# A change to a kernel

A Trainium2 kernel in raw Bass. Each change is traced through the code before it is run; then its result is given, and at the end why.

## The inputs

From the reference program:

~~~python
kernel_name = 'mk_perceiver_d1_seqx_r2_b34f76'
~~~

The reference program's inputs, by name, type and shape:

~~~text
x: float32 [1, 512, 512]
ctx_1024: float32 [1, 8192, 512]
mask_Bx1xSxS_ik0: int32 [1, 1, 512, 512]
mask_Bx1x1xS2_if1: int32 [1, 1, 1, 8192]
L0_xattn_sa_wq: float32 [512, 512]
L0_xattn_sa_bq: float32 [512]
L0_xattn_sa_wk: float32 [512, 512]
L0_xattn_sa_bk: float32 [512]
L0_xattn_sa_wv: float32 [512, 512]
L0_xattn_sa_bv: float32 [512]
L0_xattn_sa_wo: float32 [512, 512]
L0_xattn_sa_bo: float32 [512]
L0_xattn_ca_wq: float32 [512, 512]
L0_xattn_ca_bq: float32 [512]
L0_xattn_ca_wk: float32 [512, 512]
L0_xattn_ca_bk: float32 [512]
L0_xattn_ca_wv: float32 [512, 512]
L0_xattn_ca_bv: float32 [512]
L0_xattn_ca_wo: float32 [512, 512]
L0_xattn_ca_bo: float32 [512]
L0_xattn_ffn_w1: float32 [512, 2048]
L0_xattn_ffn_b1: float32 [2048]
L0_xattn_ffn_w2: float32 [2048, 512]
L0_xattn_ffn_b2: float32 [512]
L0_xattn_ln1_g: float32 [512]
L0_xattn_ln1_b: float32 [512]
L0_xattn_ln2_g: float32 [512]
L0_xattn_ln2_b: float32 [512]
L0_xattn_ln3_g: float32 [512]
L0_xattn_ln3_b: float32 [512]
L0_attn_Wq: float32 [512, 512]
L0_attn_Wkv: float32 [1024, 512]
L0_attn_Wo: float32 [512, 512]
L0_ffn_w_q: float32 [1024, 512]
L0_ffn_w_k: float32 [256, 512]
L0_ffn_w_v: float32 [256, 512]
L0_ffn_w_o: float32 [512, 1024]
L0_ffn_g1: float32 [512]
L0_ffn_g2: float32 [512]
L0_ffn_w_gate: float32 [8, 512]
L0_ffn_w1: float32 [8, 1792, 512]
L0_ffn_w3: float32 [8, 1792, 512]
L0_ffn_w2: float32 [8, 512, 1792]
~~~

## The kernel

This version passes the check below. Parts that the changes do not touch are left out, as marked.

~~~python
import functools
from contextlib import ExitStack
import concourse.bass as bass
from concourse import mybir
F32 = mybir.dt.float32
F32R = mybir.dt.float32r
I32 = mybir.dt.int32
ALU = mybir.AluOpType
ACT = mybir.ActivationFunctionType
AXX = mybir.AxisListType.X
ds = bass.ds
P = 128
T = 512
TT = T // P
# ... lines 15 to 17 left out
DH = D // HEADS
HPG = P // DH
GROUPS = HEADS // HPG
START = 1
KEYS = 256
FF = 2048
QH, KVH, HD = 8, 2, 128
E, FFN = 8, 1792
FT = FFN // P
# ... lines 27 to 34 left out
def wait(eng, sem, value):
    if isinstance(value, int) and value <= 0:
        return
    eng.wait_ge(sem, value)
# ... lines 39 to 45 left out
class Memory:
    def __init__(self, nc, ctx, prefix=""):
        self.nc, self.ctx, self.prefix = nc, ctx, prefix
    def sb(self, name, shape, dtype=F32):
        return self.ctx.enter_context(self.nc.sbuf_tensor(self.prefix + name, shape, dtype))
    def ps(self, name, shape, dtype=F32):
        return self.ctx.enter_context(self.nc.psum_tensor(self.prefix + name, shape, dtype))
    def sem(self, name):
        sem = self.nc.alloc_semaphore(self.prefix + name)
# ... lines 55 to 63 left out
def last(ap, n):
    return ap.unsqueeze(len(ap.shape)).broadcast_to([*ap.shape, n])
class Norm:
# ... lines 67 to 72 left out
    def statistics(self, step, tiles, x, eps, rms=False):
# ... lines 74 to 83 left out
        if rms:
            step(dve.tensor_tensor(tmp, mean, mean, ALU.mult))
# ... lines 86 to 91 left out
        step(dve.tensor_tensor(tmp, r, r, ALU.mult))
        step(dve.tensor_tensor(tmp, tmp, v, ALU.mult))
        step(dve.tensor_scalar(tmp, tmp, -0.5, 1.5, ALU.mult, ALU.add))
        step(dve.tensor_tensor(r, r, tmp, ALU.mult))
# ... lines 96 to 99 left out
    def apply(self, dve, t, y, x, rms=False):
        if rms:
            return dve.tensor_scalar(y[:, t, :], x[:, t, :], self.inverse(t), None, ALU.mult)
        return dve.tensor_scalar(y[:, t, :], x[:, t, :], self.mean(t), self.inverse(t), ALU.subtract, ALU.mult)
# ... lines 104 to 106 left out
    def scalar(self, act, tiles):
        self.scalar_count += 1
        some = slice(tiles[0], tiles[-1] + 1)
# ... lines 110 to 112 left out
class Turn:
# ... lines 114 to 116 left out
    def tensor(self, pe, t, src, ident):
        wait(pe, self.copied, t - 1)
        for c in range(KC):
            ins = pe.transpose(self.banks[t % 2][:, c * P:(c + 1) * P], src[:, t, c * P:(c + 1) * P], ident[:, :])
        ins.then_inc(self.turned, 1)
    def scalar(self, act, t, dst, gain=None, shift=None):
        act.wait_ge(self.turned, t + 1)
        tokens = slice(t * P, (t + 1) * P)
        if gain is None:
            ins = act.activation(dst[:, :, tokens], self.banks[t % 2][:, :].rearrange("p (c q) -> p c q", q=P), ACT.Copy)
        for c in range(KC if gain is not None else 0):
            src, out, scale = self.banks[t % 2][:, c * P:(c + 1) * P], dst[:, c, tokens], gain[:, c:c + 1]
            if shift is None:
                ins = act.activation(out, src, ACT.Copy, scale=scale)
            else:
                ins = act.activation(out, src, ACT.Identity, bias=shift[:, c:c + 1], scale=scale)
        ins.then_inc(self.copied, 1)
def phase_start(nc, g, dram):
    with ExitStack() as ctx:
# ... lines 136 to 140 left out
        dve_step, zeroed, ident_made, normed = m.sem("dve_step"), m.sem("zeroed"), m.sem("ident_made"), m.sem("normed")
        block = ctx.enter_context(nc.Block())
        @block.sync
        def _(sp):
            for t in range(TT):
                sp.dma_start(g["x"][:, t, :], dram["x"][t * P:(t + 1) * P, :]).then_inc(x_loaded[t], 16)
            load_heads(sp, g, dram, "sa", 0)
            sp.dma_start(mask_raw[:, :, :], dram["mask"].rearrange("(t p) k -> p t k", p=P)).then_inc(consts_loaded, 16)
            sp.dma_start(key_raw[:, :], row(dram["key_mask"])).then_inc(consts_loaded, 16)
        @block.gpsimd
        def _(pool):
            pool.memset(g["ident"][:, :], 0.0).then_inc(zeroed, 1)
            pool.memset(g["causal"][:, :, :], 0.0).then_inc(zeroed, 1)
            pool.wait_ge(zeroed, 2)
            pool.affine_select(out=g["ident"][:, :], in_=g["ident"][:, :], compare_op=ALU.not_equal, fill=1.0,
                               base=0, pattern=[[-1, P]], channel_multiplier=1).then_inc(ident_made, 1)
            pool.affine_select(out=g["causal"][:, :, :], in_=g["causal"][:, :, :], compare_op=ALU.is_ge, fill=-BIG,
                               base=0, pattern=[[P, TT], [-1, T]], channel_multiplier=1)
        @block.vector
        def _(dve):
            step = Steps(dve, dve_step)
            for t in range(TT):
                dve.wait_ge(x_loaded[t], 16)
                norm.vector(step, t, g["a"], g["x"], 1e-5).then_inc(normed, 1)
            dve.wait_ge(consts_loaded, 32)
            dve.tensor_scalar(g["mask"][:, :, :], mask_raw[:, :, :], 0.0, -BIG, ALU.is_equal, ALU.mult)
            dve.tensor_scalar(g["key_mask"][:, :], key_raw[:, :], 0.0, -BIG, ALU.is_equal, ALU.mult)
        @block.tensor
        def _(pe):
            pe.wait_ge(ident_made, 1)
            for t in range(TT):
                pe.wait_ge(normed, t + 1)
                turn.tensor(pe, t, g["a"], g["ident"])
        @block.scalar
        def _(act):
            for t in range(TT):
                norm.scalar(act, [t])
                if t >= 1:
                    turn.scalar(act, t - 1, g["aT"])
            turn.scalar(act, TT - 1, g["aT"])
def load_heads(sp, g, dram, name, j, q_used=None, k_used=None):
    w, q_loaded, k_loaded = g["w_heads"], g["q_loaded"][name], g["k_loaded"][name]
    columns = lambda n: dram[f"{name}_{n}"].rearrange("(c p) n -> p c n", p=P)
    first = isinstance(j, int) and j == 0
    if not first:
        sp.wait_ge(q_used, j)
    sp.dma_start(w["q"][:, :, :], columns("wq")[:, :, ds(j * P, P)]).then_inc(q_loaded, 16)
    if not first:
        sp.wait_ge(k_used, j)
    if name == "ca":
        sp.dma_start(w["kv"], columns("wkv")[:, :, ds(j * (2 * P), 2 * P)]).then_inc(k_loaded, 16)
        enc_src = dram["enc"].rearrange("(j h) (c p) n -> p j h c n", h=HPG, p=P)
        for h in range(HPG):
            sp.dma_start(g["enc"][:, h, :, :], enc_src[:, ds(j, 1), h, :, :].squeeze(1)).then_inc(k_loaded, 16)
    else:
        sp.dma_start(w["k"][:, :, :], columns("wk")[:, :, ds(j * P, P)]).then_inc(k_loaded, 16)
    if first and name != "ca":
        sp.dma_start(w["v"][:, :, :], columns("wv")).then_inc(g["v_loaded"][name], 16)
    if first and name != "attn":
        for b, src in (("bq", dram[name + "_bq"]), ("bk", dram[name + "_bk"]), ("bv", row(dram[name + "_bv"]))):
            sp.dma_start(g[b][:, :], src).then_inc(g["bias_loaded"][name], 16)
LAYER_NORM = {"sa": "ln1", "ca": "ln2"}
def load_out(sp, g, dram, name):
    sem = g["out_loaded"][name]
    sp.dma_start(g["w_out"][:, :, :], dram[name + "_wo"].rearrange("(c p) n -> p c n", p=P)).then_inc(sem, 16)
    if name == "attn":
        sp.dma_start(g["gain_cols"][:, :], dram["g1_cols"]).then_inc(sem, 16)
    else:
        ln = LAYER_NORM[name]
        for k, vector in (("bo", name + "_bo"), ("gain", ln + "_g"), ("shift", ln + "_b")):
            sp.dma_start(g[k][:, :], row(dram[vector])).then_inc(sem, 16)
        sp.dma_start(g["gain_cols"][:, :], dram[ln + "_g_cols"]).then_inc(sem, 16)
        sp.dma_start(g["shift_cols"][:, :], dram[ln + "_b_cols"]).then_inc(sem, 16)
# ... lines 214 to 220 stand in the diff
        self.groups, self.N = groups, groups * TT
        self.shifted = m.sb("shifted", [P, self.RING, HPG, T])
        self.least = m.sb("least", [P, self.N * HPG])
# ... lines 224 to 238 stand in the diff
        gr, t = s // TT, s % TT
        n = self.keys(t)
        q = slice(t * P, (t + 1) * P)
        operands = [self.qk(gr, h) for h in range(HPG)]
        if self.narrow:
            wait(pe, self.shifted_ready, HPG * s)
            for part, (a, b) in enumerate(((0, 2), (0, 3), (1, 2))):
                for h, x in enumerate(operands):
                    ins = pe.matmul(self.psS[h][:, 0:n], x[a][:, q], x[b][:, 0:n], start=(part == 0), stop=(part == 2))
                    if part == 2:
                        ins.then_inc(self.scores_ready, 1)
        else:
            for h, x in enumerate(operands):
                wait(pe, self.shifted_ready, HPG * (s - 1) + h + 1)
                for part, (a, b) in enumerate(((0, 2), (0, 3), (1, 2))):
                    ins = pe.matmul(self.psS[h][:, 0:n], x[a][:, q], x[b][:, 0:n], start=(part == 0), stop=(part == 2))
# ... lines 255 to 261 stand in the diff
                                   self.shifted[:, s % self.RING, h, c * P:(c + 1) * P], ident[:, :])
            ins.then_inc(self.turned, 1)
    def tensor_values(self, pe, s):
        gr, t = s // TT, s % TT
        chunks = self.keys(t) // P
# ... lines 267 to 285 stand in the diff
        for h in heads:
            u = HPG * s + h
            dve.wait_ge(self.scores_ready, u + 1)
            wait(dve, self.turned, HPG * (s - self.RING) + h + 1)
            dve.tensor_tensor_reduce(self.shifted[:, s % self.RING, h, 0:n], self.psS[h][:, 0:n],
                                     self.bias(gr, h, t, n), self.scale, HUGE, ALU.add, ALU.min,
                                     self.least[:, u:u + 1]).then_inc(self.shifted_ready, 1)
    def vector_inverse(self, dve, s):
        four = slice(HPG * s, HPG * (s + 1))
        dve.wait_ge(self.exps_done, HPG * (s + 1))
        if self.eps:
            dve.tensor_scalar(self.row_sum[:, four], self.row_sum[:, four], self.eps, None, ALU.add)\
# ... lines 298 to 310 stand in the diff
                self.psT[h % 2][:, 0:chunks * P].rearrange("p (c q) -> p c q", q=P))
    def vector_evacuate(self, dve, s, h):
        dve.wait_ge(self.turned, HPG * s + h + 1)
        wait(dve, self.values_done, s - 1)
        dve.tensor_copy(*self.turned_back(s, h)).then_inc(self.odd_copied, 1)
    def scalar_evacuate(self, act, s, h):
        act.wait_ge(self.turned, HPG * s + h + 1)
        wait(act, self.values_done, s - 1)
        act.activation(*self.turned_back(s, h), ACT.Copy).then_inc(self.even_copied, 1)
    def scalar_exp(self, act, s, heads):
        n = self.keys(s % TT)
        for h in heads:
            u = HPG * s + h
            act.wait_ge(self.shifted_ready, u + 1)
# ... lines 325 to 338 stand in the diff
        if self.live(i):
# ... lines 340 to 348 stand in the diff
            self.vector_shift(dve, i, (0, 1))
        if self.live(i - 1):
            self.vector_inverse(dve, i - 1)
        if self.live(i - self.LAG_TURN):
            self.vector_evacuate(dve, i - self.LAG_TURN, 3)
        if self.live(i):
            self.vector_shift(dve, i, (2, 3))
# ... lines 356 to 372 stand in the diff
    VC = KEYS // P
    with ExitStack() as ctx:
        m = Memory(nc, ctx, name + "_")
        has_bias = name + "_bq" in dram
        w, enc = g["w_heads"], g.get("enc")
        bq, bk, bv = g["bq"], g["bk"], g["bv"]
        q_hi, q_lo, k_hi, k_lo = ((g["hn_hi"][:, 2 * x:2 * x + 2, :] if lo == 0 else g["hn_lo"][:, 2 * x:2 * x + 2, :])
                                  for x in range(2) for lo in range(2))
        if strided:
            kv = m.sb("kv", [P, 2, KEYS])
            v = m.sb("v", [P, 2, HPG, VC, DH])
            v_of = lambda gr, h, c: v[:, gr % 2, h, c, :]
            bias = lambda gr, h, t, n: g["key_mask"][:, (gr * HPG + h) * KEYS:(gr * HPG + h + 1) * KEYS]
        else:
            v_all = m.sb("v_all", [P, TT, D])
            v_of = lambda gr, h, c: v_all[:, c, gr * P + h * DH:gr * P + (h + 1) * DH]
            bias = lambda gr, h, t, n: g["causal" if kind == "causal" else "mask"][:, t, 0:n]
        def head(gr, h):
            rows = slice(h * DH, (h + 1) * DH)
            columns = slice(h % 2 * KEYS, (h % 2 + 1) * KEYS) if strided else slice(0, T)
            b = gr % 2
            return q_hi[rows, b, :], q_lo[rows, b, :], k_hi[rows, b, columns], k_lo[rows, b, columns]
        core = Core(m, GROUPS, head, v_of, bias, (lambda t: (t + 1) * P) if kind == "causal" else (lambda t: keys),
                    DH, lambda gr, t: g["oT"][:, gr, :], -DH ** -0.5, eps)
# ... lines 397 to 401 left out
        k_loads = 1 + (HPG if strided else 0)
        first_k = core.psT[0]
        v_banks = (core.psS[0], core.psS[1], core.psT[1], core.psO[0])
        block = ctx.enter_context(nc.Block())
# ... lines 406 to 408 left out
        def _(sp):
            load_out(sp, g, dram, name)
            for j in range(1, GROUPS):
                load_heads(sp, g, dram, name, j, q_ready, k_ready)
        @block.tensor
        def _(pe):
            def project_q(j):
                pe.wait_ge(q_loaded, 16 * j + 16)
                wait(pe, v_copied if strided else k_lo_done, j)
# ... lines 418 to 420 left out
            def project_k(j, bank):
                pe.wait_ge(k_loaded, 16 * k_loads * (j + 1))
                if bank is psP:
                    pe.wait_ge(q_lo_done, j + 1)
                if strided:
                    for pair in range(2):
                        for c in range(KC):
                            for h in (pair, pair + 2):
                                rows = slice(h // 2 * 2 * DH, (h // 2 + 1) * 2 * DH)
                                ins = pe.matmul(bank[rows, pair * KEYS:(pair + 1) * KEYS],
                                                w["kv"][:, c, h * 2 * DH:(h + 1) * 2 * DH], enc[:, h, c, :],
                                                start=(c == 0), stop=(c == KC - 1))
                else:
                    for c in range(KC):
                        ins = pe.matmul(bank[:, :], w["k"][:, c, :], g["aT"][:, c, :], start=(c == 0), stop=(c == KC - 1))
                ins.then_inc(k_ready, 1)
            def turn_values(j):
# ... lines 438 to 441 left out
                for half in range(2):
                    for c in range(VC):
                        ins = pe.transpose(psP[:, (half * VC + c) * P:(half * VC + c + 1) * P],
                                           kv[:, half, c * P:(c + 1) * P], g["ident"][:, :])
# ... lines 446 to 457 left out
            for i in core.iterations():
                gr, at = place(i)
                if at == 0 and gr < GROUPS:
                    pe.wait_ge(q_lo_done, gr + 1)
                    pe.wait_ge(k_lo_done, gr + 1)
                if i == 0 and not strided:
                    pe.wait_ge(v_copied, TT)
                if at == core.LAG_VALUES and gr < GROUPS and strided:
                    pe.wait_ge(v_copied, gr + 1)
                core.tensor(pe, i, g["ident"])
                if gr + 1 < GROUPS:
                    if at == 0:
                        project_q(gr + 1)
                    if at == 1:
                        project_k(gr + 1, psP)
                    if at == 2 and strided:
                        turn_values(gr + 1)
        @block.scalar
        def _(act):
            def round_q(j):
# ... lines 478 to 481 left out
                else:
                    act.activation(out, psP[:, :], ACT.Copy).then_inc(q_hi_done, 1)
            def round_k(j, bank):
                act.wait_ge(k_ready, j + 1)
                out = k_hi[:, j % 2, :]
                if has_bias:
                    act.activation(out, bank[:, :], ACT.Identity, bias=bk[:, j:j + 1]).then_inc(k_hi_done, 1)
                else:
                    act.activation(out, bank[:, :], ACT.Copy).then_inc(k_hi_done, 1)
                if strided:
                    wait(act, v_ready, j)
                    act.activation(kv[:, :, :].rearrange("p a k -> p (a k)"), bank[:, :], ACT.Copy).then_inc(kv_copied, 1)
            if has_bias:
                act.wait_ge(bias_loaded, 48)
            round_q(0)
            round_k(0, first_k)
            for i in core.iterations():
                gr, at = place(i)
                if gr + 1 < GROUPS:
                    if at == 1:
                        round_q(gr + 1)
# ... lines 503 to 512 stand in the diff
                if has_bias:
                    dve.scalar_tensor_tensor(lo, bank[:, :], b, hi.bitcast(F32), ALU.add, ALU.subtract).then_inc(done, 1)
                else:
                    dve.tensor_tensor(lo, bank[:, :], hi.bitcast(F32), ALU.subtract).then_inc(done, 1)
            def rest_q(j):
                dve.wait_ge(q_hi_done, j + 1)
                rest(q_lo[:, j % 2, :], q_hi[:, j % 2, :], psP, bq[:, j:j + 1], q_lo_done)
            def rest_k(j, bank):
                dve.wait_ge(k_hi_done, j + 1)
                if strided:
                    dve.wait_ge(kv_copied, j + 1)
                rest(k_lo[:, j % 2, :], k_hi[:, j % 2, :], bank, bk[:, j:j + 1], k_lo_done)
            def pick_values(j):
                dve.wait_ge(v_ready, j + 1)
                wait(dve, core.values_done, TT * (j - 1))
# ... lines 528 to 548 left out
            for i in core.iterations():
                gr, at = place(i)
                if gr + 1 < GROUPS:
                    if at == 1:
                        rest_q(gr + 1)
                    if at == 2:
                        rest_k(gr + 1, psP)
                    if at == 3 and strided:
                        pick_values(gr + 1)
                core.vector(dve, i)
def phase_project(nc, g, dram, name, prefetch):
    decoder = name != "attn"
    with ExitStack() as ctx:
# ... lines 562 to 565 left out
        names = "done dve_step pool_step normed begun".split()
        done, dve_step, pool_step, normed, begun = (m.sem(n) for n in names)
        w, loaded = g["w_out"], g["out_loaded"][name]
        block = ctx.enter_context(nc.Block())
        @block.sync
        def _(sp):
            prefetch(sp)
        @block.tensor
        def _(pe):
            pe.wait_ge(loaded, out_loads(name))
            lag = 3 if decoder else TT
            for t in range(TT + lag):
                if t < TT:
                    for c in range(KC):
                        ins = pe.matmul(acc[t][:, :], g["oT"][:, c, t * P:(t + 1) * P], w[:, c, :],
                                        start=(c == 0), stop=(c == KC - 1))
                    ins.then_inc(done, 1)
                if t >= lag:
                    pe.wait_ge(normed, t - lag + 1)
                    turn.tensor(pe, t - lag, normed_x, g["ident"])
        @block.scalar
        def _(act):
            act.wait_ge(loaded, out_loads(name))
            for t in range(TT + 1):
                if t < TT and decoder:
                    norm.scalar(act, [t])
                if t in (0, 2) and not decoder:
                    norm.scalar(act, HALVES[t // 2])
                    norm.scalar(act, HALVES[t // 2])
                if t >= 1:
                    turn.scalar(act, t - 1, g["aT"], g["gain_cols"], g["shift_cols"] if decoder else None)
        @block.vector
        def _(dve):
            step = Steps(dve, dve_step)
            into = g["a"] if decoder else g["x"]
            if decoder:
                dve.wait_ge(loaded, out_loads(name))
                step(dve.tensor_tensor(into[:, :, :], into[:, :, :], middle(g["bo"][:, :], TT), ALU.add))
            for tiles in [[t] for t in range(TT)] if decoder else HALVES:
                for t in tiles:
                    dve.wait_ge(done, t + 1)
                    ins = dve.tensor_tensor(into[:, t, :], into[:, t, :], acc[t][:, :], ALU.add)
                step(ins)
                norm.statistics(step, tiles, into, 1e-6 if decoder else 1e-5)
                if decoder:
                    for t in tiles:
                        norm.apply(dve, t, normed_x, into).then_inc(normed, 1)
                else:
                    for t in tiles:
                        ins = norm.apply(dve, t, g["a"], into)
                    step(ins)
                    norm.statistics(step, tiles, g["a"], 1e-5, rms=True)
                    for t in tiles:
                        norm.apply(dve, t, normed_x, g["a"], rms=True).then_inc(normed, 1)
        @block.gpsimd
        def _(pool):
            step = Steps(pool, pool_step)
            for t in range(TT if decoder else 0):
                pool.wait_ge(normed, t + 1)
                pool.sem_inc(begun, 1)
                step(pool.tensor_tensor(g["a"][:, t, :], normed_x[:, t, :], g["gain"][:, :], ALU.mult))
                step(pool.tensor_tensor(g["a"][:, t, :], g["a"][:, t, :], g["shift"][:, :], ALU.add))
# ... lines 628 to 632 left out
def quantisation_scales(step, s):
    dve = step.eng
    step(dve.tensor_tensor(s[:, SCALE, :], s[:, HI, :], s[:, LO, :], ALU.subtract))
    step(dve.tensor_scalar(s[:, SCALE, :], s[:, SCALE, :], 1e-5, 1.0 / 15.0, ALU.max, ALU.mult))
    step(dve.reciprocal(s[:, INV, :], s[:, SCALE, :]))
    step(dve.tensor_tensor(s[:, BASE, :], s[:, LO, :], s[:, INV, :], ALU.mult))
    step(dve.tensor_scalar(s[:, BASE, :], s[:, BASE, :], -1.0, ROUND, ALU.mult, ALU.add))
# ... lines 640 to 644 left out
        ins = act.activation(out[:, b, :], w[:, b, :], ACT.Relu, bias=s[:, BASE, b:b + 1], scale=s[:, INV, b:b + 1])
# ... lines 646 to 650 left out
        ins = pool.tensor_scalar(w[:, b, :], w[:, b, :], s[:, SHIFT, b:b + 1], s[:, SCALE, b:b + 1], ALU.add, ALU.mult)
# ... lines 652 to 663 left out
def phase_mlp(nc, g, dram):
    N = FF // P
    UNITS = [range(i, min(i + T // P, ATTN_BLK)) for i in range(0, ATTN_BLK, T // P)]
    U = len(UNITS)
    with ExitStack() as ctx:
# ... lines 669 to 690 left out
        block = ctx.enter_context(nc.Block())
        def live(n):
            return not isinstance(n, int) or 0 <= n < N
# ... lines 694 to 702 left out
        def _(sp):
            sp.dma_start(b1[:, :], dram["ffn_b1"]).then_inc(rows_loaded, 16)
            for k, name in (("b2", "ffn_b2"), ("gain", "ln3_g"), ("shift", "ln3_b")):
                sp.dma_start(rows[k][:, :], row(dram[name])).then_inc(rows_loaded, 16)
            load_heads(sp, g, dram, "attn", 0)
            def each(n, f):
                if live(n - 1) and live(n + 1):
                    wait(sp, w2_lo_done, n)
                    load_mlp_tile(sp, g, dram, n + 1, 1 - f, 1)
                if live(n) and live(n + 2):
                    wait(sp, w1_lo_done, n + 1)
                    load_mlp_tile(sp, g, dram, n + 2, f, 0)
                if live(n - 1) and live(n + 1):
                    wait(sp, scaled, n)
                    load_attn_blocks(sp, g, dram, n + 1, 1 - f)
            steps(sp, each)
        @block.gpsimd
        def _(pool):
            pool.memset(zero[:, :], 0.0).then_inc(zeroed, 1)
            def each(n, f):
                if live(n - 2):
                    pool.wait_ge(rounded, n - 1)
                    pool.sem_inc(begun, 1)
                    dequantise_groups(pool, quantised[:, f, :, :], scales[f], range(ATTN_BLK)).then_inc(dequantised, 1)
                if live(n):
                    pool.wait_ge(relu_done, n + 1)
                    wait(pool, out_done, n - 1)
                    pool.sem_inc(begun, 1)
                    pool.tensor_tensor(hT_lo[:, f, :], hT[:, f, :], hT_hi[:, f, :].bitcast(F32), ALU.subtract)\
                        .then_inc(h_split, 1)
            steps(pool, each)
        @block.tensor
        def _(pe):
# ... lines 736 to 738 left out
            def each(n, f):
                if live(n - 3):
                    pe.wait_ge(dequantised, n - 2)
                    wait(pe, blocks_copied, U * (n - 3))
# ... lines 743 to 747 left out
                if live(n):
                    pe.wait_ge(w1_lo_done, n + 1)
                    wait(pe, relu_done, n - 1)
# ... lines 751 to 773 left out
            pe.wait_ge(blocks_copied, U * N)
# ... lines 775 to 778 left out
        def _(act):
            def split_hi(n, f, part, done):
                act.wait_ge(g["mlp_loaded"][2 * part + f], 8 * (n - f) + 16)
                act.activation(w_hi[:, part, f, :], raw[:, part, f, :], ACT.Copy).then_inc(done, 1)
            def each(n, f):
                if live(n - 3):
                    for u, unit in enumerate(UNITS):
                        act.wait_ge(blocks_turned, U * (n - 3) + u + 1)
                        act.activation(g["wT"][:, ds((n - 3) * (ATTN_BLK * P) + unit[0] * P, len(unit) * P)],
                                       turn.banks[u][:, 0:len(unit) * P], ACT.Copy).then_inc(blocks_copied, 1)
                if live(n + 1):
                    wait(act, h_ready, n)
                    split_hi(n + 1, 1 - f, 0, w1_hi_done)
                if live(n):
                    wait(act, out_done, n - 1)
# ... lines 794 to 798 left out
                if live(n):
# ... lines 800 to 802 left out
                    wait(act, h_split, n - 1)
                    wait(act, out_done, n - 1)
# ... lines 805 to 814 left out
        def _(dve):
# ... lines 816 to 827 left out
            def each(n, f):
# ... lines 829 to 833 left out
                if live(n):
# ... lines 835 to 838 left out
                    wait(dve, dequantised, n - 1)
# ... lines 840 to 846 left out
            step.n = first_scales + N * SCALE_STEPS
            dve.wait_ge(closed, 1)
            for tiles in HALVES:
# ... lines 850 to 853 left out
                for t in tiles:
                    ins = dve.scalar_tensor_tensor(normed_x[:, t, :], g["a"][:, t, :], norm.mean(t), rows["gain"][:, :],
                                                   ALU.subtract, ALU.mult)
                step(ins)
                for t in tiles:
                    ins = dve.scalar_tensor_tensor(g["x"][:, t, :], normed_x[:, t, :], norm.inverse(t), g["x"][:, t, :],
                                                   ALU.mult, ALU.add)
# ... lines 861 to 864 left out
def quantise(step, w, small):
# ... lines 866 to 870 left out
    step(dve.tensor_scalar(scale, scale, 1e-5, 1.0 / 15.0, ALU.max, ALU.mult))
    step(dve.reciprocal(inv, scale))
    step(dve.tensor_tensor(base, lo, inv, ALU.mult))
    step(dve.tensor_scalar(base, base, -1.0, ROUND, ALU.mult, ALU.add))
    step(dve.tensor_scalar(base, base, ROUND, 0.0, ALU.subtract, ALU.max))
    step(dve.tensor_scalar(base, base, 15.0, None, ALU.min))
    step(dve.tensor_tensor(w, w, last(inv, GS), ALU.mult))
    step(dve.tensor_scalar(w, w, ROUND, None, ALU.add))
    step(dve.scalar_tensor_tensor(w, w, ROUND, last(base, GS), ALU.subtract, ALU.add))
    step(dve.tensor_scalar(w, w, 0.0, 15.0, ALU.max, ALU.min))
    step(dve.tensor_tensor(w, w, last(base, GS), ALU.subtract))
    step(dve.tensor_tensor(w, w, last(scale, GS), ALU.mult))
def phase_qkv(nc, g, dram):
    rows = QKV_TILES * P
    with ExitStack() as ctx:
# ... lines 886 to 898 left out
        block = ctx.enter_context(nc.Block())
        @block.sync
        def _(sp):
            for k, tile in rope.items():
                sp.dma_start(tile[:, :, :], dram[k].rearrange("(t p) d -> p t d", p=P)).then_inc(loaded, 16)
        @block.tensor
        def _(pe):
            for n in range(3 * TT):
                t, col = (n, 2 * T) if n < TT else ((n - TT) // 2, (n - TT) % 2 * T)
                if n >= 8:
                    pe.wait_ge(kv_copied, n - 7)
                for c in range(KC):
                    ins = pe.matmul(ps[n % 8][:, :], g["aT"][:, c, t * P:(t + 1) * P],
                                    g["wT"][:, c * rows + col:c * rows + col + T], start=(c == 0), stop=(c == KC - 1))
                ins.then_inc(ready, 1)
            for i, h in enumerate(HEAD_ORDER):
                pe.wait_ge(rotated, 1 if h >= QH else 2)
                pe.wait_ge(q_copied, 2 * TT)
                wait(pe, lo_copied, i - 1)
                for t in range(TT):
                    src = q[:, t, h * HD:(h + 1) * HD] if h < QH else g["kv"][:, t, h - QH, :]
                    ins = pe.transpose(ps[i % 2][:, t * P:(t + 1) * P], src, g["ident"][:, :])
                ins.then_inc(turned, 1)
        @block.scalar
        def _(act):
            for n in range(3 * TT):
                act.wait_ge(ready, n + 1)
                if n < TT:
                    act.activation(g["kv"][:, n, :, :].rearrange("p h d -> p (h d)"), ps[n][:, :], ACT.Copy).then_inc(kv_copied, 1)
                else:
                    t, half = (n - TT) // 2, (n - TT) % 2
                    act.activation(q[:, t, half * T:(half + 1) * T], ps[n % 8][:, :], ACT.Copy).then_inc(q_copied, 1)
            for i, h in enumerate(HEAD_ORDER):
                act.wait_ge(turned, i + 1)
                act.activation(hi_of(h), ps[i % 2][:, :], ACT.Copy).then_inc(copied, 1)
        def rotate(step, x, cos, sin, heads):
            dve = step.eng
            halves = x.rearrange("p (n d) -> p n d", d=HD // 2)
            pc, psn = (part[:, i, 0:heads * HD].rearrange("p (n d) -> p n d", d=HD // 2) for i in range(2))
            dve.tensor_tensor(pc, halves, middle(cos, 2 * heads), ALU.mult)
            step(dve.tensor_tensor(psn, halves, middle(sin, 2 * heads), ALU.mult))
# ... lines 940 to 943 left out
        def _(dve):
            step = Steps(dve, dve_step)
            dve.wait_ge(loaded, 32)
            dve.wait_ge(kv_copied, 4)
            quantise(step, kv_flat, small)
            for t in range(TT):
                k = g["kv"][:, t, 0:KVH, :].rearrange("p h d -> p (h d)")
                rotate(step, k, rope["cos"][:, t, :], rope["sin"][:, t, :], KVH)
            dve.sem_inc(rotated, 1)
            for t in range(TT):
                dve.wait_ge(q_copied, 2 * t + 2)
                rotate(step, q[:, t, :], rope["cos"][:, t, :], rope["sin"][:, t, :], QH)
            dve.sem_inc(rotated, 1)
            for i, h in enumerate(HEAD_ORDER):
                dve.wait_ge(copied, i + 1)
                dve.tensor_tensor(lo_of(h), ps[i % 2][:, :], hi_of(h).bitcast(F32), ALU.subtract).then_inc(lo_copied, 1)
def phase_gqa_attention(nc, g):
    with ExitStack() as ctx:
        m = Memory(nc, ctx, "gqa_")
        shared = lambda j, h: (HPG * j + h) // (QH // KVH)
        core = Core(
            m, QH // HPG, lambda j, h: (g["q_hi"][:, HPG * j + h, :], g["q_lo"][:, HPG * j + h, :],
                                        g["k_hi"][:, shared(j, h), :], g["k_lo"][:, shared(j, h), :]),
            lambda j, h, c: g["kv"][:, c, KVH + shared(j, h), :], lambda j, h, t, n: g["causal"][:, t, 0:n],
            lambda t: (t + 1) * P, HD, lambda j, t: g["oT"][:, HPG * j:HPG * (j + 1), t * P:(t + 1) * P],
            -HD ** -0.5, 0.0)
        block = ctx.enter_context(nc.Block())
        @block.tensor
        def _(pe):
            for i in core.iterations():
                core.tensor(pe, i, g["ident"])
        @block.scalar
# ... lines 976 to 985 stand in the diff
                core.vector(dve, i)
def phase_router(nc, g, dram):
    chunks = QH * HD // P
    with ExitStack() as ctx:
        m = Memory(nc, ctx, "router_")
        norm, turn = Norm(m), Turn(m)
        hn = m.sb("hn", [P, TT, D])
        gain_cols, wg = m.sb("gain_cols", [P, KC]), m.sb("wg", [P, KC, E])
        earlier = m.sb("earlier", [P, E, E])
        logits, e, picked, rw = (m.sb(n, [P, TT, E]) for n in ("logits", "exps", "picked", "rw"))
        above, level = (m.sb(n, [P, TT, E, E]) for n in ("above", "level"))
# ... lines 997 to 1001 left out
        names = ("loaded done dve_step pool_step begun normed ones tri logits_ready shifted exps_ready "
                 "rw_ready rwT_ready rwT_copied spread spread_copied").split()
        (loaded, done, dve_step, pool_step, begun, normed, ones, tri, logits_ready, shifted, exps_ready,
         rw_ready, rwT_ready, rwT_copied, spread, spread_copied) = (m.sem(n) for n in names)
        block = ctx.enter_context(nc.Block())
        @block.sync
        def _(sp):
            sp.dma_start(gain_cols[:, :], dram["g2_cols"]).then_inc(loaded, 16)
            sp.dma_start(wg[:, :, :], dram["w_gate"]).then_inc(loaded, 16)
        @block.gpsimd
        def _(pool):
            pool.memset(earlier[:, :, :], 1.0).then_inc(ones, 1)
            pool.wait_ge(ones, 1)
            pool.affine_select(out=earlier[:, :, :], in_=earlier[:, :, :], compare_op=ALU.is_gt, fill=0.0,
                               base=0, pattern=[[1, E], [-1, E]], channel_multiplier=0).then_inc(tri, 1)
            for t in range(TT):
                pool.wait_ge(normed, t + 1)
                pool.sem_inc(begun, 1)
                pool.tensor_tensor(g["x"][:, t, :], g["x"][:, t, :], g["a"][:, t, :], ALU.add)
        @block.tensor
        def _(pe):
            wo = g["wT"][:, QKV_TILES * KC * P:].rearrange("p (c n) -> p c n", n=D)
            for t in range(TT + 1):
                if t < TT:
                    for c in range(chunks):
                        ins = pe.matmul(acc[t][:, :], g["oT"][:, c, t * P:(t + 1) * P], wo[:, c, :],
                                        start=(c == 0), stop=(c == chunks - 1))
                    ins.then_inc(done, 1)
                if t >= 1:
                    pe.wait_ge(normed, t)
                    turn.tensor(pe, t - 1, hn, g["ident"])
# ... lines 1033 to 1040 left out
            for t in range(TT):
                ins = pe.transpose(psR[0:E, t * P:(t + 1) * P], rw[:, t, :], g["ident"][:, :])
            ins.then_inc(rwT_ready, 1)
            pe.wait_ge(rwT_copied, 1)
            for x in range(E):
                wait(pe, spread_copied, x - 1)
# ... lines 1047 to 1049 left out
        def _(act):
            act.wait_ge(loaded, 32)
            for t in range(TT + 1):
                if t < TT:
                    norm.scalar(act, [t])
                if t >= 1:
                    turn.scalar(act, t - 1, g["aT"], gain_cols)
            act.wait_ge(shifted, 1)
            act.activation(e[:, :, :], e[:, :, :], ACT.Exp).then_inc(exps_ready, 1)
            for x in range(E):
                act.wait_ge(spread, x + 1)
                act.activation(g["rw"][:, x, :], turn.banks[x % 2][:, :], ACT.Copy).then_inc(spread_copied, 1)
        @block.vector
        def _(dve):
            step = Steps(dve, dve_step)
            for x in range(E):
                dve.tensor_copy(pick[:, x, :], g["ident"][0:E, x:x + 1].broadcast_to([E, P]))
            for t in range(TT):
                dve.wait_ge(done, t + 1)
                step(dve.tensor_tensor(g["a"][:, t, :], g["a"][:, t, :], acc[t][:, :], ALU.add))
                norm.vector(step, t, hn, g["a"], 1e-5, rms=True).then_inc(normed, 1)
# ... lines 1071 to 1076 left out
            step(dve.tensor_tensor(e[:, :, :], logits[:, :, :], last(col[:, 0, :], E), ALU.subtract))
            dve.sem_inc(shifted, 1)
            mine = last(logits[:, :, :], E)
# ... lines 1080 to 1083 left out
            step(dve.tensor_tensor(level[:, :, :, :], level[:, :, :, :],
                                   earlier[:, :, :].unsqueeze(1).broadcast_to([P, TT, E, E]), ALU.mult))
# ... lines 1086 to 1089 left out
            step(dve.tensor_tensor(picked[:, :, :], picked[:, :, :], e[:, :, :], ALU.mult))
            step(dve.tensor_reduce(col[:, 1, :], picked[:, :, :], AXX, ALU.add))
            step(dve.reciprocal(col[:, 2, :], col[:, 1, :]))
            dve.tensor_tensor(rw[:, :, :], picked[:, :, :], last(col[:, 2, :], E), ALU.mult).then_inc(rw_ready, 1)
# ... lines 1094 to 1096 left out
def phase_experts(nc, g, dram, out):
    N = E * FT
    UNIT = T
    with ExitStack() as ctx:
# ... lines 1101 to 1117 left out
        block = ctx.enter_context(nc.Block())
        def live(n):
            return not isinstance(n, int) or 0 <= n < N
# ... lines 1121 to 1129 left out
        def _(sp):
            def each(n, j):
                if live(n + 4):
                    wait(sp, scaled, 3 * n + 3)
                    sp.dma_start(raw[j][:, :, :], dram["w_moe"][ds(n + 4, 1), :, :].squeeze(0)
                                 .rearrange("p (b k) -> p b k", b=BLK)).then_inc(loaded[j], 16)
            steps(sp, each)
            for t in range(TT):
                sp.wait_ge(added, t + 1)
                sp.dma_start(out[t * P:(t + 1) * P, :], g["x"][:, t, :]).then_inc(stored, 16)
            sp.wait_ge(stored, 16 * TT)
        @block.vector
        def _(dve):
# ... lines 1143 to 1157 left out
            def each(n, j):
# ... lines 1159 to 1167 left out
                if live(n):
                    dve.wait_ge(h_ready, 2 * n + 2)
                    wait(dve, up_done, n - 1)
                    dve.tensor_tensor(gate[:, j % 2, :], psH3[:, :], rw_row(g, n), ALU.mult).then_inc(gate_done, 1)
# ... lines 1172 to 1176 left out
                if live(n):
                    dve.wait_ge(up_done, n + 1)
                    wait(dve, out_done, n - 1)
# ... lines 1180 to 1185 left out
        def _(act):
            def scale_blocks(n, j, r):
                if r == 0:
                    act.wait_ge(scales_ready, n + 1)
                wait(act, turned, 3 * (n - 2) + r + 1)
                scale_groups(act, deq[j % 2], raw[j], scales[j], range(4 * r, 4 * r + 4)).then_inc(scaled, 1)
            def hi_unit(n, j, r):
                act.wait_ge(turned, 3 * n + r + 1)
                act.activation(wT_hi[j % 2][:, r, :], psT[(3 * j + r) % 2][:, :], ACT.Copy).then_inc(hi_copied, 1)
            def each(n, j):
# ... lines 1196 to 1200 left out
                if live(n):
                    act.wait_ge(h_ready, 2 * n + 1)
                    wait(act, up_done, n - 1)
# ... lines 1204 to 1213 left out
        def _(pool):
            pool.memset(zero[:, :], 0.0).then_inc(zeroed, 1)
            def dequantise(n, j, r):
                pool.wait_ge(rounded, 3 * n + r + 1)
                pool.sem_inc(begun, 1)
                dequantise_groups(pool, deq[j % 2], scales[j], range(4 * r, 4 * r + 4)).then_inc(dequantised, 1)
            def each(n, j):
                if live(n):
                    pool.wait_ge(silu_done, n + 1)
                    pool.wait_ge(gate_done, n + 1)
                    wait(pool, up_lo_done, n - 1)
                    pool.tensor_tensor(up[:, j % 2, :], silu[:, j % 2, :], gate[:, j % 2, :], ALU.mult)\
                        .then_inc(up_done, 1)
                if live(n + 2):
                    dequantise(n + 2, (j + 2) % 4, 0)
                if live(n):
                    pool.wait_ge(up_hi_done, n + 1)
                    pool.tensor_tensor(up_lo[:, j % 2, :], up[:, j % 2, :], up_hi[:, j % 2, :].bitcast(F32),
                                       ALU.subtract).then_inc(up_lo_done, 1)
                if live(n + 2):
                    dequantise(n + 2, (j + 2) % 4, 1)
                    dequantise(n + 2, (j + 2) % 4, 2)
            steps(pool, each)
        @block.tensor
        def _(pe):
# ... lines 1239 to 1241 left out
            def hidden(n, j, r, ps):
                pe.wait_ge(lo_copied, 3 * n + r + 1)
                wait(pe, silu_done if r == 0 else gate_done, n)
# ... lines 1245 to 1251 left out
            def turn_unit(n, j, r):
                pe.wait_ge(dequantised, 3 * n + r + 1)
                wait(pe, lo_copied, 3 * n + r - 1)
# ... lines 1255 to 1292 left out
             "ident": m.sb("ident", [P, P]), "causal": m.sb("causal", [P, TT, T])}
# ... lines 1294 to 1367 left out
def kernel(**inputs):
# ... lines 1369 to 1373 left out
    dram = {n[:-5]: nc.dram_tensor(n, a.shape, mybir.dt.from_np(a.dtype), kind="ExternalInput").ap()
# ... lines 1375 to 1379 left out
~~~

## The check

Each version is built for the chip and then run in the instruction-level simulator with its race detector on. The run must end, and the outputs must be finite and agree with the reference within bounds. A version can fail by a data race, a semaphore race, a deadlock, NaN or inf, wrong values, a read of memory that it has not written, or a refusal by the build. The simulator fills memory that was never written with NaN and refuses most reads of bytes that still belong to an earlier tile.

## Change 1, to the kernel above

~~~diff
--- before.py
+++ after.py
@@ -214,7 +214,7 @@
 def out_loads(name):
     return 16 * (2 if name == "attn" else 6)
 class Core:
-    LAG_TURN, LAG_VALUES, RING = 2, 3, 3
+    LAG_TURN, LAG_VALUES, LAG_NORM, LAG_OUT, RING = 1, 2, 3, 4, 3
     def __init__(self, m, groups, qk, v, bias, keys, width, out, scale, eps):
         self.narrow, self.width, self.scale, self.eps = width < P, width, scale, eps
         self.qk, self.v, self.bias, self.keys, self.out = qk, v, bias, keys, out
@@ -224,15 +224,16 @@
         self.row_sum = m.sb("row_sum", [P, self.N * HPG])
         self.row_inv = m.sb("row_inv", [P, self.N * HPG])
         self.probsT = m.sb("probsT", [P, 2, HPG, TT, P])
+        self.normed = m.sb("normed", [P, 2, HPG, width])
         self.psS = [m.ps(f"psS{i}", [P, T]) for i in range(HPG)]
         self.psT = [m.ps(f"psT{i}", [P, T]) for i in range(2)]
         self.psO = [m.ps(f"psO{i}", [P, T]) for i in range(1 if self.narrow else 2)]
-        (self.scores_ready, self.shifted_ready, self.exps_done, self.eps_added, self.inverse_ready, self.probs_ready,
+        (self.scores_ready, self.shifted_ready, self.exps_done, self.eps_added, self.inverse_ready, self.out_normed, self.out_turned,
          self.turned, self.even_copied, self.odd_copied, self.values_done, self.out_copied) = (m.sem(n) for n in (
-             "scores_ready", "shifted_ready", "exps_done", "eps_added", "inverse_ready", "probs_ready",
+             "scores_ready", "shifted_ready", "exps_done", "eps_added", "inverse_ready", "out_normed", "out_turned",
              "turned", "even_copied", "odd_copied", "values_done", "out_copied"))
     def iterations(self):
-        return range(self.N + self.LAG_VALUES + 1)
+        return range(self.N + self.LAG_OUT)
     def live(self, s):
         return 0 <= s < self.N
     def tensor_scores(self, pe, s):
@@ -255,7 +256,7 @@
                 ins.then_inc(self.scores_ready, 1)
     def tensor_turn(self, pe, s, heads, ident):
         for h in heads:
-            pe.wait_ge(self.probs_ready, HPG * s + h + 1)
+            pe.wait_ge(self.exps_done, HPG * s + h + 1)
             wait(pe, self.odd_copied if h % 2 else self.even_copied, 2 * s + h // 2)
             for c in range(self.keys(s % TT) // P):
                 ins = pe.transpose(self.psT[h % 2][:, c * P:(c + 1) * P],
@@ -267,19 +268,23 @@
         pe.wait_ge(self.even_copied, 2 * s + 2)
         pe.wait_ge(self.odd_copied, 2 * s + 2)
         if self.narrow:
-            if t == 0:
-                wait(pe, self.out_copied, gr)
-            for c in range(chunks):
-                for h in range(HPG):
-                    ins = pe.matmul(self.psO[0][h * self.width:(h + 1) * self.width, t * P:(t + 1) * P],
-                                    self.v(gr, h, c), self.probsT[:, s % 2, h, c, :], start=(c == 0), stop=(c == chunks - 1))
+            wait(pe, self.out_copied, s // 2 - 1)
         else:
             wait(pe, self.out_copied, s - 1)
-            for h in range(HPG):
-                for c in range(chunks):
-                    ins = pe.matmul(self.psO[s % 2][:, h * P:(h + 1) * P], self.v(gr, h, c),
-                                    self.probsT[:, s % 2, h, c, :], start=(c == 0), stop=(c == chunks - 1))
+        bank, w = self.psO[0 if self.narrow else s % 2], self.width
+        for h in range(HPG):
+            first = (t * P if self.narrow else 0) + h * w
+            for c in range(chunks):
+                ins = pe.matmul(bank[:, first:first + w], self.probsT[:, s % 2, h, c, :], self.v(gr, h, c),
+                                start=(c == 0), stop=(c == chunks - 1))
         ins.then_inc(self.values_done, 1)
+    def tensor_turn_out(self, pe, s, ident):
+        pe.wait_ge(self.out_normed, s + 1)
+        heads = self.normed[:, s % 2, :, :].rearrange("p h d -> p (h d)")
+        bank, first = (self.psO[0], s % TT * P) if self.narrow else (self.psO[s % 2], 0)
+        for c in range(HPG * self.width // P):
+            ins = pe.transpose(bank[:, first + c * P:first + (c + 1) * P], heads[:, c * P:(c + 1) * P], ident[:, :])
+        ins.then_inc(self.out_turned, 1)
     def vector_shift(self, dve, s, heads):
         gr, t = s // TT, s % TT
         n = self.keys(t)
@@ -298,13 +303,14 @@
                .then_inc(self.eps_added, 1)
             dve.wait_ge(self.eps_added, s + 1)
         dve.reciprocal(self.row_inv[:, four], self.row_sum[:, four]).then_inc(self.inverse_ready, 1)
-    def gpsimd_normalise(self, pool, s):
-        n = self.keys(s % TT)
-        pool.wait_ge(self.inverse_ready, s + 1)
-        for h in range(HPG):
-            u = HPG * s + h
-            p = self.shifted[:, s % self.RING, h, 0:n]
-            pool.tensor_scalar(p, p, self.row_inv[:, u:u + 1], 1.0, ALU.mult, ALU.mult).then_inc(self.probs_ready, 1)
+    def vector_normalise(self, dve, s):
+        dve.wait_ge(self.values_done, s + 1)
+        dve.wait_ge(self.inverse_ready, s + 1)
+        wait(dve, self.out_turned, s - 1)
+        bank, first = (self.psO[0], s % TT * P) if self.narrow else (self.psO[s % 2], 0)
+        values = bank[:, first:first + HPG * self.width].rearrange("p (h d) -> p h d", h=HPG)
+        dve.tensor_tensor(self.normed[:, s % 2, :, :], values, last(self.row_inv[:, HPG * s:HPG * (s + 1)], self.width),
+                          ALU.mult).then_inc(self.out_normed, 1)
     def turned_back(self, s, h):
         chunks = self.keys(s % TT) // P
         return (self.probsT[:, s % 2, h, 0:chunks, :],
@@ -325,14 +331,17 @@
             p = self.shifted[:, s % self.RING, h, 0:n]
             act.activation(p, p, ACT.Exp, bias=self.least[:, u:u + 1], scale=-1.0,
                            accum_out=self.row_sum[:, u:u + 1]).then_inc(self.exps_done, 1)
-    def scalar_out(self, act, s):
-        if self.narrow and s % TT != TT - 1:
+    def vector_out(self, dve, s):
+        gr, t = s // TT, s % TT
+        if self.narrow and t % 2 == 0:
             return
-        act.wait_ge(self.values_done, s + 1)
-        src = self.psO[0 if self.narrow else s % 2][:, :]
-        if not self.narrow:
-            src = src.rearrange("p (h q) -> p h q", h=HPG)
-        act.activation(self.out(s // TT, s % TT), src, ACT.Copy).then_inc(self.out_copied, 1)
+        dve.wait_ge(self.out_turned, s + 1)
+        if self.narrow:
+            columns = slice((t - 1) * P, (t + 1) * P)
+            out, src = self.out(gr, t)[:, columns], self.psO[0][:, columns]
+        else:
+            out, src = self.out(gr, t), self.psO[s % 2][:, :].rearrange("p (h q) -> p h q", h=HPG)
+        dve.tensor_copy(out, src).then_inc(self.out_copied, 1)
     def tensor(self, pe, i, ident):
         if self.live(i - self.LAG_TURN):
             self.tensor_turn(pe, i - self.LAG_TURN, (0, 1), ident)
@@ -340,9 +349,15 @@
             self.tensor_scores(pe, i)
         if self.live(i - self.LAG_TURN):
             self.tensor_turn(pe, i - self.LAG_TURN, (2, 3), ident)
+        if self.live(i - self.LAG_NORM):
+            self.tensor_turn_out(pe, i - self.LAG_NORM, ident)
         if self.live(i - self.LAG_VALUES):
             self.tensor_values(pe, i - self.LAG_VALUES)
     def vector(self, dve, i):
+        if self.live(i - self.LAG_OUT):
+            self.vector_out(dve, i - self.LAG_OUT)
+        if self.live(i - self.LAG_NORM):
+            self.vector_normalise(dve, i - self.LAG_NORM)
         if self.live(i - self.LAG_TURN):
             self.vector_evacuate(dve, i - self.LAG_TURN, 1)
         if self.live(i):
@@ -356,17 +371,12 @@
     def scalar(self, act, i):
         if self.live(i - self.LAG_TURN):
             self.scalar_evacuate(act, i - self.LAG_TURN, 0)
-        if self.live(i - self.LAG_VALUES - 1):
-            self.scalar_out(act, i - self.LAG_VALUES - 1)
         if self.live(i):
             self.scalar_exp(act, i, (0,))
         if self.live(i - self.LAG_TURN):
             self.scalar_evacuate(act, i - self.LAG_TURN, 2)
         if self.live(i):
             self.scalar_exp(act, i, (1, 2, 3))
-    def gpsimd(self, pool, i):
-        if self.live(i - 1):
-            self.gpsimd_normalise(pool, i - 1)
 def phase_attention(nc, g, dram, name, kind, eps=0.0):
     strided = kind == "strided"
     keys = KEYS if strided else T
@@ -503,10 +513,6 @@
                     if at == 2:
                         round_k(gr + 1, psP)
                 core.scalar(act, i)
-        @block.gpsimd
-        def _(pool):
-            for i in core.iterations():
-                core.gpsimd(pool, i)
         @block.vector
         def _(dve):
             def rest(lo, hi, bank, b, done):
@@ -976,10 +982,6 @@
         def _(act):
             for i in core.iterations():
                 core.scalar(act, i)
-        @block.gpsimd
-        def _(pool):
-            for i in core.iterations():
-                core.gpsimd(pool, i)
         @block.vector
         def _(dve):
             for i in core.iterations():
~~~

### Trace

1. Hunks in order.
- Constants: LAG_TURN 2→1, LAG_VALUES 3→2, new LAG_NORM 3 and LAG_OUT 4; RING stays 3.
- `__init__`: adds SBUF `normed`, drops `probs_ready`, adds `out_normed` and `out_turned`.
- `iterations`: still N+4 trips.
- `tensor_turn`: waits on `exps_done`.
- `tensor_values`: operands swapped, output is tokens by features, new narrow `out_copied` wait.
- `tensor_turn_out`: transposes `normed` back into `psO`.
- Pool normalise removed; `vector_normalise` reads `psO` and `row_inv` and writes `normed`.
- `scalar_out` becomes `vector_out`, which in narrow mode copies half a bank on odd t.
- `tensor`, `vector`: new calls; `scalar`: the `scalar_out` call is removed. Both gpsimd blocks are removed.

2. Shapes. HPG = 4. Narrow width is P/4 = 32. `probsT[:, s % 2, h, c, :]` is [keys, 128 queries] and is stationary; v is [keys, w] and moves. The product is [128 queries, w] at `bank[:, first:first + w]`. Narrow t=1, h=2 gives columns 192:224; wide h=3 gives 384:512. Both fit one 2 KiB bank. Matmul to PSUM is legal. `normed` flattened is [128, 128] narrow and [128, 512] wide, and its transpose puts (h d) on partitions, as `g["oT"][:, gr, :]` wants. The wide output keeps "p (h q)". Shapes hold.

3. Arithmetic. `row_inv` is per query and head, and the query is now the output partition. `last(self.row_inv[:, four], width)` broadcasts it over features, so scaling after the values matmul equals scaling the probabilities. eps still enters `row_sum` before the reciprocal. Values agree up to rounding. The multiply has one PSUM input and one SBUF input, which VectorE allows.

4. Are the exponentials complete before the transpose? `pe.wait_ge(self.exps_done, HPG * s + h + 1)` matches ScalarE's increments in u order. No Pool rewrite remains in between. Reuse of slot s%3 waits `turned` at 4(s-3)+h+1, which follows the reading transpose. Every `probs_ready` wait printed has gone with its producer.

5. Deadlock, trip i=0: PE does scores(0); VectorE shifts(0); ScalarE exps(0). Trip 1: PE turn(0; 0,1) needs exps_done 2, met in ScalarE trip 0. ScalarE evacuate(0,0) and VectorE evacuate(0,1) follow those turns; turn(0;2,3) needs even_copied 1 and odd_copied 1, met by them. Trip 3: VectorE normalise(0) needs values_done 1, from PE trip 2; PE turn_out(0) needs out_normed 1, from the head of VectorE trip 3. Trip 4: vector_out(0) wide needs out_turned 1, from PE trip 3. Wide values(2) in PE trip 4 needs out_copied 1, supplied there. The last trip N+3 has only vector_out(N-1), after turn_out(N-1) in trip N+2. No cycle appears.

6. Projection interplay. With strided keys, `if at == core.LAG_VALUES` now waits at at=2. values(4gr) first runs in trip 4gr+2, after that wait, while pick_values(gr) was issued at trip 4(gr-1)+3. It closes. The non-strided prologue borrows psO[0] for v, closed by `pe.wait_ge(v_copied, TT)` at i=0.

7. `normed` ring: normalise(s) waits out_turned s-1, so turn_out(s-2) has read the slot. turn_out(s) waits out_normed s+1 before overwriting the columns that normalise read. `row_inv` is covered by the inverse_ready wait.

8. Narrow psO[0] by bytes. values(4) rewrites columns 0:128. Its wait is 4//2-1 = 1, and the first increment is vector_out(1), which copied 0:256. values(6) waits 2, which covers vector_out(3) on 256:512. No byte is overwritten early.

9. Narrow psO[0] by bank. All four query tiles share this one bank, and the Trainium skill's PSUM page warns that TensorE writing while VectorE reads the same bank and quadrant collides, even on disjoint columns. First pair: values(s+1) against normalise(s). PE trip s+3 runs turn_out(s), which waits out_normed s+1, before values(s+1). This pair is ordered.

10. Second pair: vector_out(s), s odd, against values(s+1). Take s=1. PE trip 4 issues turn_out(1), giving out_turned 2, then values(2). values(2) waits even_copied 6, odd_copied 6 and out_copied 2//2-1 = 0, which is skipped. It writes columns 256:384 over all partitions. VectorE trip 5 runs vector_out(1) with `dve.wait_ge(self.out_turned, s + 1)`, that is 2, and reads columns 0:256 of the same bank.

11. Does any other edge order them? VectorE work before vector_out(1) includes evacuate(3,3), needing turned 16, and shift(4), needing the scores of trip 4; both come from PE before turn_out(1). The values_done waits met by then are at most 2 for evacuate(3), while values(2) raises it to 3. normalise(2) waits for 3 but follows vector_out(1). In the other direction values(2) does not wait for out_copied 1. Nothing orders the pair. In a middle trip, s=3 with values(4) waits out_copied 1 while vector_out(3) gives 2: the same gap. The old code let t=0 wait for the whole group's copy.

12. Would later PE writes add to it? turn_out(2) waits out_normed 3, and normalise(2) is behind vector_out(1) on VectorE's FIFO with its completion awaited, so only values(s+1) is exposed. In wide mode values(s+1) uses the other bank, and values(s+2) waits out_copied s+1, so that core is clean.

13. Space: `normed` adds 1 KiB narrow and 4 KiB wide per partition; the total cannot be formed from the printed lines. PSUM tensors are unchanged.

14. Weighing: values, bytes and liveness hold. The remaining fault is the unordered TensorE write and VectorE read of psO[0] in every narrow attention phase. The gap is structural, though in time VectorE's evacuations and shifts probably let values(2) finish first, and the bytes are disjoint. A detector working on order and banks should report it; one working on bytes only would pass this version. The forecast is a bank conflict.

Verdict before the run: it fails with a data race (chance of passing: 42 in 100).

### Result

The version failed with a data race.

~~~text
PsumBankConflict: PSUM bank conflict (core 0): DVE READ(sa_psO0) and the earlier PE WRITE(sa_psO0) both use PSUM bank 6, partitions 0-31, and nothing orders them: the earlier instruction is PE instruction #316 and engine DVE is only synchronized with PE instructions through #304.
Prior Instruction I-629 :  PE Matmult out=[dt.float32@sa_psO0_set+64:[[512, 128], [1, 32]]] in=[dt.float32@sa_v_all_set+1728:[[2048, 128], [1, 32]], dt.float32@sa_probsT_set+1408:[[4096, 128], [1, 128]]] start_tensor_calc=False stop_tensor_calc=True tile_size=(128, 128) tile_position=(0, 0) 
Current Instruction I-1635 : DVE TensorCopy wait:S[sa_out_turned]>=4 out=[dt.float32@rw_set+256:[[4096, 128], [1, 256]]] in=[dt.float32@sa_psO0_set+256:[[512, 128], [1, 256]]]  update:S[sa_out_copied]++1
~~~

## Trying a fix

Step 11 found this in its middle-trip case: PE #316 is values(4), head 2, chunk 3, columns 64:96; the DVE copy, out_turned>=4, is vector_out(3). Making values(4) await that copy would deadlock the same wait for values(2) against rest_q(2), so vector_out must wait for values(s+1).

~~~diff
--- before.py
+++ after.py
@@ -338,4 +338,5 @@
         dve.wait_ge(self.out_turned, s + 1)
         if self.narrow:
+            dve.wait_ge(self.values_done, min(s + 2, self.N))
             columns = slice((t - 1) * P, (t + 1) * P)
             out, src = self.out(gr, t)[:, columns], self.psO[0][:, columns]
~~~

values(s+1) runs in PE trip s+3 and waits only for copies through vector_out(s-2), so the new wait closes no cycle; min handles the last copy, which has no following values. The next PE write, turn_out(s+1), waits for normalise(s+1), behind the copy on VectorE. Bytes stay disjoint and no space is added. The remaining risk is a later fault in the strided or wide phases, which the first failure may have hidden. Chance of passing: 86 in 100.

The patched version passed the check.

The pass confirms that the added wait removes the conflict without a deadlock in the simulator; the patched version was not run on a chip. The patch cures the fault. It gives up only the freedom to copy before `values(s+1)`. "must wait for values(s+1)" is too strong: in narrow mode `vector_out(s)` could instead stand at the end of VectorE trip s+3, with `values(s+1)` waiting for that copy. By the printed lines this orders the pair too; it was not run. The deadlock against `rest_q(2)` rests on left-out lines and was not run.

## Why change 1 failed

The rule comes from the Trainium skill's PSUM page: two engines may not access one bank in one quadrant unordered, even at disjoint columns.

Before the change, narrow `scalar_out` copied once per group, after `values_done` for its last tile, and `tensor_values` at t=0 waited for that copy. So no values matmul could meet a copy of `psO[0]`.

A chip is exposed too: if the accesses overlap, the page gives `PSUM_COLLISION` and mostly wrong data for the reader.

The trace in hindsight. The forecast was right. Steps 10 and 11 decided it: right bank, right short wait, and the reported pair (s=3) named as the same gap.

Step 11 is likely false for its worked case: "Nothing orders the pair" at s=1. PE trip 4 ends with `project_q(gr + 1)`, that is `project_q(2)`, after `values(2)`; VectorE trip 5 runs `rest_q(2)` before `core.vector(dve, i)`, and waits there on `q_hi_done`. That likely orders them; `place` and parts of the helpers are left out. In `sa`, trip 7 has no such call, so s=3 is open.

Step 14's timing, "probably let values(2) finish first", was a guess. The result settles that the detector works on banks. The patched version passed, so no second fault was hidden from this check.

To carry over. When a semaphore wait is loosened because tiles use disjoint columns, check every access to the PSUM bank, read or write, against those of the other engines in the same quadrant, and include the caller's interleaved projection waits before calling a pair ordered or unordered.
